# A change to a kernel

A Trainium2 kernel in raw Bass. Each change is traced through the code before it is run; then its result is given, and at the end why.

## The inputs

From the reference program:

~~~python
kernel_name = 'mk_prb_d2_jaxref_r8_58c9eb'
~~~

The reference program's inputs, by name, type and shape:

~~~text
L0_attn_hidden_states: float32 [2, 1024, 128]
L0_attn_q_w: float32 [768, 128]
L0_attn_k_w: float32 [768, 128]
L0_attn_v_w: float32 [192, 128]
L0_attn_a_w: float32 [6, 128]
L0_attn_b_w: float32 [6, 128]
L0_attn_g_w: float32 [192, 128]
L0_attn_o_w: float32 [128, 192]
L0_attn_conv_q_w: float32 [768, 4]
L0_attn_conv_k_w: float32 [768, 4]
L0_attn_conv_v_w: float32 [192, 4]
L0_attn_A_log: float32 [6]
L0_attn_dt_bias: float32 [6]
L0_attn_norm_weight: float32 [192]
L0_ffn_Wqkv: float32 [6, 128, 3072]
L0_ffn_q_scale: float32 [6, 64]
L0_ffn_k_scale: float32 [6, 64]
L0_ffn_Wo: float32 [6, 1024, 128]
L0_ffn_ln_g: float32 [6, 128]
L0_ffn_ln_b: float32 [6, 128]
L0_ffn_W1: float32 [6, 128, 682]
L0_ffn_b1: float32 [6, 682]
L0_ffn_W2: float32 [6, 341, 128]
L0_ffn_b2: float32 [6, 128]
L1_attn_Wq: float32 [128, 128]
L1_attn_bq: float32 [128]
L1_attn_Wk: float32 [128, 128]
L1_attn_bk: float32 [128]
L1_attn_Wv: float32 [128, 128]
L1_attn_bv: float32 [128]
L1_attn_Wo: float32 [128, 128]
L1_attn_bo: float32 [128]
L1_ffn_col_emb: float32 [16, 128]
L1_ffn_gate_w1: float32 [128, 64]
L1_ffn_gate_b1: float32 [64]
L1_ffn_gate_w2: float32 [64, 16]
L1_ffn_gate_b2: float32 [16]
L1_ffn_W_cols: float32 [16, 128, 32]
L1_ffn_b_cols: float32 [16, 32]
L1_ffn_proj_w: float32 [512, 128]
L1_ffn_proj_b: float32 [128]
L1_ffn_ln_g: float32 [128]
L1_ffn_ln_b: float32 [128]
~~~

## The kernel

This version passes the check below. Parts that the changes do not touch are left out, as marked.

~~~python
from contextlib import ExitStack
from dataclasses import dataclass
import numpy as np
import concourse.bass as bass
from concourse import mybir
F32 = mybir.dt.float32
BF16 = mybir.dt.bfloat16
I32 = mybir.dt.int32
ALU = mybir.AluOpType
ACT = mybir.ActivationFunctionType
AX = mybir.AxisListType.X
P = 128
BATCH, SEQ, D = 2, 1024, 128
# ... lines 14 to 19 left out
    def sb(name, shape, dt=F32):
        return ctx.enter_context(nc.sbuf_tensor(name, shape, dt))
    def ps(name, shape, dt=F32):
        return ctx.enter_context(nc.psum_tensor(name, shape, dt))
    def sem(name):
        taken.append(nc.alloc_semaphore(name))
        return taken[-1]
# ... lines 27 to 45 left out
        last = eng.tensor_tensor(y, tmp, y, ALU.mult)
# ... lines 47 to 49 left out
def normalise(nc, x, xn, xnT, ident, tag, begin_loads):
    GT = 4
    with ExitStack() as ctx:
        sb, ps, sem = buffers(nc, ctx)
# ... lines 54 to 58 left out
        st_rdy, mv_rdy, rs_rdy, xn_rdy, tp_done, xnT_rdy, tick = (sem(f"{tag}_{s}") for s in (
# ... lines 60 to 65 left out
        def _(dve):
# ... lines 67 to 73 left out
            dve.wait_ge(rs_rdy, RSQRT_STEPS)
# ... lines 75 to 86 left out
        def _(act):
            for g in range(NT // GT):
                act.wait_ge(tp_done, g + 1)
                act.activation(xnT(GT * g, GT), tp[g % 2][:].rearrange("p t q -> p (t q)"), ACT.Copy).then_inc(xnT_rdy, 1)
# ... lines 91 to 105 left out
        sb, ps, sem = buffers(nc, ctx)
# ... lines 107 to 162 left out
def delta_inputs(nc, ident, xnT, qT, kT, vT, gate, beta, rinv, decay, weights, kept):
    beta, logdecay = beta
    with ExitStack() as ctx:
        sb, ps, sem = buffers(nc, ctx)
# ... lines 167 to 184 left out
        zab_ps, sums = small[:, 0:NT * 2 * GH], small[:, NT * 2 * GH:NT * 2 * GH + 3 * SMALL]
# ... lines 186 to 233 left out
        def _(pe):
# ... lines 235 to 243 left out
            def sum_squares(b, head):
# ... lines 245 to 247 left out
                for c in range(SEQ // 512):
                    mm = pe.matmul(norms[c][0:2 * GH, :], unit[:, 2 * GH - 1 - head:4 * GH - 1 - head],
                                   sqd[head % 2][:, 512 * c:512 * c + 512], start=(head == 0), stop=(head == 2 * GH - 1),
                                   skip_group_check=True)
# ... lines 252 to 259 left out
            def rates():
                for t in range(NT):
                    mm = pe.matmul(zab_ps[:, 2 * GH * t:2 * GH * t + 2 * GH], token_tile(t), w_abg[:, 0:2 * GH], start=True, stop=True,
                                   skip_group_check=True)
# ... lines 264 to 295 left out
        def _(act):
# ... lines 297 to 316 left out
            act.activation(zab[:].rearrange("p t h -> p (t h)"), zab_ps, ACT.Copy).then_inc(ab_rdy, 1)
# ... lines 318 to 424 left out
def delta_chunks(nc, spare, ident, identb, kqT, vT, gate, beta, logdecay, rinv, decay, kept, dram):
    with ExitStack() as ctx:
        sb, ps, sem = buffers(nc, ctx)
# ... lines 428 to 470 left out
        def has(m):
            return 0 <= m < UNITS
# ... lines 473 to 477 left out
        def half(a):
# ... lines 479 to 481 left out
        def heads(bank, n=P, k=HALF, at=0):
# ... lines 483 to 516 left out
        def _(pe):
# ... lines 518 to 537 left out
            def decays(m, a):
# ... lines 539 to 541 left out
                bank = heads(g_ps[1 - a])
# ... lines 543 to 560 left out
            def lower4(m):
                pe.wait_ge(ic_rdy, m + 1)
                for h in range(GH):
                    for g in range(P // TILE):
                        r = strip(g)
                        mm = pe.matmul(u4_ps[r, h, :], amt[m % AMT][r, h, 0, r], ic[m % 2][r, h, 0:BLK], start=True, stop=True,
                                       skip_group_check=True)
                mm.then_inc(u_done, 1)
            def left4(m):
                pe.wait_ge(u_rdy, 3 * m + 1)
                pe.wait_ge(ttf_rdy, m)
                for h in range(GH):
                    for g in range(P // TILE):
                        r = strip(g)
                        pe.matmul(w4_ps[r, h, :], icT[m % 2][r, h, :], u4[r, h, 0:BLK], start=True, stop=True, skip_group_check=True)
                        mm = pe.matmul(w4T_ps[r, h, :], u4[r, h, :], icT[m % 2][r, h, BLK:TILE], start=True, stop=True,
                                       skip_group_check=True)
# ... lines 578 to 585 left out
            def left5(m):
                pe.wait_ge(u_rdy, 3 * m + 2)
                for h in range(GH):
                    pe.matmul(w5_ps[strip(1), h, :], icT[m % 2][strip(1), h, :], u5[strip(1), h, :], start=True, stop=True,
                              skip_group_check=True)
# ... lines 591 to 594 left out
            def lower6(m):
                pe.wait_ge(t_rdy, 2 * m + 2)
                pe.wait_ge(up_rdy, m + 1)
                for h in range(GH):
                    mm = pe.matmul(u6_ps[P // 2:P, h, :], amt[m % AMT][0:P // 2, h, 0, P // 2:P], upper[:, h, :], start=True, stop=True,
                                   skip_group_check=True)
                mm.then_inc(u_done, 1)
            def left6(m):
                pe.wait_ge(u_rdy, 3 * m + 3)
                pe.wait_ge(tt_rdy, m + 1)
                for h in range(GH):
                    mm = pe.matmul(w6_ps[0:P // 2, h, :], u6[P // 2:P, h, :], invT[m % 2][P // 2:P, h, P // 2:P], start=True, stop=True,
                                   skip_group_check=True)
# ... lines 608 to 619 left out
            def solve(m, a):
                pe.wait_ge(r_rdy, m + 1)
                pe.wait_ge(ttf_rdy, m + 1)
                for h in range(HALF * a, HALF * a + HALF):
                    mm = pe.matmul(s_ps[:, HV * h:HV * h + WIDE * HV], invT[m % 2][:, h, :], rhs[:, h:h + WIDE, :], start=True, stop=True,
                                   skip_group_check=True)
                mm.then_inc(x_done, 1)
            def to_state(m, p):
# ... lines 628 to 632 left out
                else:
                    pe.wait_ge(kn_rdy, 2 * m + 2)
                    for h in range(GH):
                        c = VD + HV * h
                        mm = pe.matmul(s_ps[:, c:c + WIDE * HV], kn[:, h, :], xd[:, h:h + WIDE, :], start=True, stop=True,
                                       skip_group_check=True)
# ... lines 639 to 679 left out
        def _(act):
            def keep_lower4(m):
                act.wait_ge(u_done, 3 * m + 1)
                act.activation(u4[:, :, 0:BLK], u4_ps, ACT.Copy, scale=second[:, 1:2]).then_inc(u_rdy, 1)
            def keep_upper(m):
                act.wait_ge(t_rdy, 2 * m + 1)
                act.activation(upper[strip(0), :, 0:TILE], ic[m % 2][strip(0)], ACT.Copy)
                act.activation(upper[strip(1), :, TILE:2 * TILE], ic[m % 2][strip(1)], ACT.Copy).then_inc(up_rdy, 1)
# ... lines 688 to 698 left out
            def keep_lower6(m):
                act.wait_ge(u_done, 3 * m + 3)
                act.activation(u6[P // 2:P], u6_ps[P // 2:P], ACT.Copy).then_inc(u_rdy, 1)
            def keep_keys(m, a):
# ... lines 703 to 705 left out
                act.activation(kn[:, half(a), :], heads(g_ps[1 - a]), ACT.Copy).then_inc(kn_rdy, 1)
            def decay_factors(m, a):
# ... lines 708 to 710 left out
                act.activation(gt[:, half(a), :], heads(g_ps[1 - a]), ACT.Exp).then_inc(gt_rdy, 1)
# ... lines 712 to 836 left out
        def _(pool):
# ... lines 838 to 861 left out
            def scale_gate(m):
                t = place(m)[1]
                tile = gate[:, t, :].rearrange("p (h v) -> p h v", h=GH)
                pool.tensor_tensor(tile, tile, rinv[:, 0:GH, t:t + 1].to_broadcast([P, GH, HV]), ALU.mult).then_inc(scaled, 1)
# ... lines 866 to 886 left out
def pack_delta_weights(q_w, k_w, v_w, a_w, b_w, g_w, o_w, conv_q_w, conv_k_w, conv_v_w):
# ... lines 888 to 893 left out
    return (w_qkv, w_abg, np.ascontiguousarray(conv.reshape(NBLK, P, KCONV).transpose(1, 0, 2)),
            np.ascontiguousarray(wo.reshape(len(VB), P, D).transpose(1, 0, 2)))
DEPTH, HEADS, DH, WIN = 6, 16, 64, 32
INNER = HEADS * DH
DFF = int(D * 4 * 2 / 3)
HP = HEADS // 2
NWIN = P // WIN
FB = [(0, 128), (128, 128), (256, DFF - 256)]
C_QKV, C_V, C_WO = 0, 2 * INNER, 3 * INNER
C_W1 = C_WO + HP * D
C_W2 = C_W1 + 2 * DFF
C_B1 = C_W2 + len(FB) * D
# ... lines 906 to 909 left out
TILES = DEPTH * NT
GT = 4
GROUPS = TILES // GT
FIRST_SLOT, LAST_SLOT = -3, TILES + 5
RN = 2 * HEADS + GT
NEWTON = 14
def group_at(n, offset):
    k, r = divmod(n - 5 - offset, GT)
    return k if r == 0 and 0 <= k < GROUPS else None
def vw_loads(m):
    return 8 if m % TB else 6
VW_TOTAL = [sum(vw_loads(i) for i in range(m + 1)) * 16 for m in range(TILES)]
PAIR = 2
OUT_UNITS = NT // PAIR
def local_layers(nc, x, h0, og, ident, identb, dram):
    with ExitStack() as ctx:
        sb, ps, sem = buffers(nc, ctx)
        H = sb("l_H", [P, BATCH, SEQ + 1])
        wts = [sb(f"l_wts{i}", [P, NWC]) for i in range(2)]
        scales = [sb(f"l_scales{i}", [P, 4, DH]) for i in range(2)]
        tab = [sb(f"l_tab{i}", [P, 4, TB, DH]) for i in range(2)]
        maskb = sb("l_maskb", [P, 2, 2 * WIN], BF16)
# ... lines 932 to 938 left out
        qT = [sb(f"l_qT{i}", [P, HP, P]) for i in range(2)]
        kT = sb("l_kT", [P, HP, WIN + 2 * P])
        vn = [sb(f"l_vn{i}", [P, 2, 512]) for i in range(2)]
        vw = [sb(f"l_vw{i}", [P, NWIN, 512]) for i in range(2)]
        mx = sb("l_mx", [P, HEADS])
        rs = [sb(f"l_rs{i}", [P, HEADS]) for i in range(2)]
# ... lines 945 to 951 stand in the diff
        mv = sb("l_mv", [P, GT, 2])
        shift = sb("l_shift", [P, GT])
        xn = sb("l_xn", [P, GT, D])
# ... lines 955 to 962 left out
        o_wo = oT[:, 0:len(VB), :]
        o_sq = [sd[:, 3 * i:3 * i + 3, :].rearrange("p a k -> p (a k)") for i in range(2)]
        o_oT = [pT[:, 4 * i:4 * i + 4, :].rearrange("p (k c) q -> p k c q", k=PAIR) for i in range(2)]
# ... lines 966 to 968 left out
        S = ps("l_S", [P, HEADS, 2 * WIN])
        T = [ps(f"l_T{i}", [P, 512]) for i in range(2)]
        O = [ps(f"l_O{i}", [P, 512]) for i in range(2)]
        o_tp = [T[i][:].rearrange("p (k c q) -> p k c q", k=PAIR, c=len(VB)) for i in range(2)]
        o_yp = [bank.rearrange("p (t d) -> p t d", d=D) for bank in (
            S[:, 0:HP, :].rearrange("p a k -> p (a k)"), S[:, HP:HEADS, :].rearrange("p a k -> p (a k)"), O[0][:], O[1][:])]
        (o_ld, x_ld, wo_rdy, ms_rdy, rs_step, o_turned, o_oT_rdy, o_y_done, o_x_rdy, o_tick) = (sem("o_" + n) for n in (
            "ld", "x_ld", "wo_rdy", "ms_rdy", "rs_step", "turned", "oT_rdy", "y_done", "x_rdy", "tick"))
# ... lines 977 to 980 left out
        init = sem("l_init")
        h0_done, h0_rdy = sem("l_h0_done"), sem("l_h0_rdy")
        tab_rdy = sem("l_tab_rdy")
# ... lines 984 to 994 stand in the diff
            "g_done", "gl_rdy", "a_done", "u_rdy", "f_done", "f_rdy", "edge_rdy", "side_rdy"))
        shift_rdy = sem("l_shift_rdy")
        back_done, back_rdy = sem("l_back_done"), sem("l_back_rdy")
# ... lines 998 to 1008 left out
        def has(m):
            return 0 <= m < TILES
        @block.sync
        def _(sp):
# ... lines 1013 to 1017 left out
            def tables(layer):
                sp.dma_start(tab[layer % 2][:], dram["l_tables"]).then_inc(tab_ld[layer % 2], 16)
                sp.dma_start(scales[layer % 2][:].rearrange("p a d -> p (a d)"),
                             dram["l_scales"][layer:layer + 1].broadcast_to([P, 4 * DH])).then_inc(tab_ld[layer % 2], 16)
            def spread_values(m):
                p = m % 2
                sp.wait_ge(v_rdy, 2 * m + 2)
                if m >= 2:
                    sp.wait_ge(pv_done, m - 1)
                else:
                    sp.wait_ge(init, 2)
                for e in range(2):
                    r = DH * e
                    if m % TB:
                        sp.dma_start(vw[p][r:r + WIN, 0, :], vn[1 - p][P - WIN:P, e, :]).then_inc(vw_rdy, 16)
                    sp.dma_start(vw[p][r + WIN:r + DH, 0, :], vn[p][0:WIN, e, :]).then_inc(vw_rdy, 16)
                    sp.dma_start(vw[p][r:r + DH, 2, :], vn[p][WIN:WIN + DH, e, :]).then_inc(vw_rdy, 16)
                    if e == 0:
                        sp.dma_start(vw[p][r:r + DH, 3, :], vn[p][DH:P, e, :]).then_inc(vw_rdy, 16)
                    else:
                        sp.dma_start(vw[p][r:r + DH, 1, :], vn[p][0:DH, e, :]).then_inc(vw_rdy, 16)
# ... lines 1039 to 1062 left out
        def _(pe):
# ... lines 1064 to 1079 left out
                          start=True, stop=True).then_inc(pq_done, 1)
            def project_v(m):
                if m == 0:
                    pe.wait_ge(w_ld[0], w_need(0))
# ... lines 1084 to 1090 stand in the diff
                              start=True, stop=True).then_inc(v_done, 1)
            def masks(m):
                pe.wait_ge(sd_rdy, m)
                if m == 0:
                    pe.wait_ge(const_ld, 16)
                for e in range(2):
                    pe.matmul(S[:, HP * e:HP * e + HP, :], identb[:],
                              maskb[:, (1 if m % TB == 0 else 0):(2 if m % TB == 0 else 1), :].to_broadcast([P, HP, 2 * WIN]),
                              start=True, stop=False, skip_group_check=True)
            def scores(m, pairs):
                p = m % 2
                if pairs[0] == 0:
                    pe.wait_ge(qkT_rdy, 4 * m + 4)
                    if p == 0:
                        pe.wait_ge(kc_rdy, m // 2 + 1)
                for pair in pairs:
                    for wd in range(NWIN):
                        for e in range(2):
                            r = slice(DH * e, DH * e + DH)
                            last = pe.matmul(S[WIN * wd:WIN * wd + WIN, HP * e + pair, :],
                                             qT[p][r, pair, WIN * wd:WIN * wd + WIN],
                                             kT[r, pair, P * p + WIN * wd:P * p + WIN * wd + 2 * WIN],
                                             start=False, stop=True, skip_group_check=True)
                if pairs[-1] == HP - 1:
# ... lines 1115 to 1125 stand in the diff
                    last = pe.transpose(T[half][:, P * i:P * i + P], pn[m % 2][:, 4 * half + i, :, :].rearrange("p e k -> p (e k)"), ident[:])
# ... lines 1127 to 1137 stand in the diff
                    pe.wait_ge(gl_rdy, 3 * group_at(n, 3) + 3)
                    pe.wait_ge(u_rdy, 3 * group_at(n, 3) + 1)
                if group_at(n, 4) is not None:
# ... lines 1141 to 1168 stand in the diff
                    if m >= 2:
                        pe.wait_ge(pT_rdy, 2 * (m - 2) + 2)
                    elif m == 1:
                        pe.wait_ge(qkT_rdy, c + 3)
                else:
                    pe.wait_ge(qkT_rdy, 4 * m + c - 1)
                for i in range(4):
                    last = pe.transpose(T[c % 2][:, P * i:P * i + P], qk[:, c, P * i:P * i + P], ident[:])
# ... lines 1177 to 1182 stand in the diff
                last.then_inc(y_done, 1)
            def bank_free(n, bank):
# ... lines 1185 to 1191 stand in the diff
                if group_at(n, 4) is not None:
                    pe.wait_ge(f_rdy, group_at(n, 4) + 1)
                bank_free(n, 0)
                for i in range(GT):
                    last = pe.transpose(O[0][:, P * i:P * i + P], H[:, b, c + P * i:c + P * i + P], ident[:])
                last.then_inc(x_done, 1)
            def turn_norm(n, k):
                pe.wait_ge(xn_rdy, k + 1)
                bank_free(n, 0)
                for i in range(GT):
                    last = pe.transpose(O[0][:, P * i:P * i + P], xn[:, i, :], ident[:])
                last.then_inc(xnT_done, 1)
            def gates(k, i):
                c0, cn = FB[i]
                c = C_W1 + DFF + c0
                pe.matmul(O[i % 2][0:cn, :], wts[(k // 4) % 2][:, c:c + cn], xnT[:], start=True, stop=True).then_inc(g_done, 1)
            def linears(k, i):
                c0, cn = FB[i]
                c = C_W1 + c0
                pe.matmul(O[(i + 1) % 2][0:cn, :], wts[(k // 4) % 2][:, c:c + cn], xnT[:], start=True, stop=True).then_inc(a_done, 1)
# ... lines 1212 to 1250 left out
            for n in range(FIRST_SLOT, LAST_SLOT + 1):
# ... lines 1252 to 1310 left out
                if group_at(n, 4) is not None and group_at(n, 4) >= GROUPS - 4:
                    turn_back(n, group_at(n, 4))
                if has(n + 3):
                    project(n + 3, 0)
# ... lines 1315 to 1322 stand in the diff
                i = 4 * m + j
                act.wait_ge(pq_done, i + 1)
                if i >= 2:
                    act.wait_ge(ss_rdy, i - 1)
                act.activation(sq[:, j % 2, :], A[j % 2][:], ACT.Square).then_inc(sq_rdy, 1)
            def keep_pT(m, half):
                act.wait_ge(pT_done, 2 * m + 2 - half)
                if m >= 1:
                    act.wait_ge(pv_done, m)
                act.activation(pT[:, 4 * half:4 * half + 4, :].rearrange("p a q -> p (a q)"), T[half][:], ACT.Copy).then_inc(pT_rdy, 1)
            def exps(m):
# ... lines 1334 to 1348 stand in the diff
                src = T[c % 2][:].rearrange("p (a q) -> p a q", q=P)
                if c < 2:
                    if m >= 2:
                        act.wait_ge(s_done, m - 1)
                    dst = qT[p][:, 4 * c:4 * c + 4, :]
                else:
                    if m >= 1:
                        act.wait_ge(s_done, m)
                    dst = kT[:, 4 * (c - 2):4 * (c - 2) + 4, WIN + P * p:WIN + P * p + P]
                act.activation(dst, src, ACT.Copy).then_inc(qkT_rdy, 1)
            def keep_v(m):
                if m >= 2:
                    act.wait_ge(pv_done, m - 1)
                if m >= 1:
                    act.wait_ge(vw_rdy, VW_TOTAL[m - 1])
                for e in range(2):
                    act.wait_ge(v_done, 2 * m + e + 1)
                    act.activation(vn[m % 2][:, e, :], O[e][:], ACT.Copy).then_inc(v_rdy, 1)
            def keep_x(k):
                act.wait_ge(x_done, k + 1)
                act.wait_ge(xn_rdy, k)
                act.activation(xt[:].rearrange("p a d -> p (a d)"), O[0][:], ACT.Copy).then_inc(x_rdy, 1)
            def keep_norm(k):
# ... lines 1372 to 1374 left out
                act.activation(xnT[:], O[0][:], ACT.Identity, scale=w[:, C_LN:C_LN + 1], bias=w[:, C_LN + 1:C_LN + 2]).then_inc(xnT_rdy, 1)
# ... lines 1376 to 1389 left out
            for g in range(4):
                b, c = group_cols(g)
                act.wait_ge(h0_done, g + 1)
                act.activation(H[0:DH, b, c:c + 512], banks[g][0:DH, :], ACT.Copy).then_inc(h0_rdy, 1)
# ... lines 1394 to 1402 left out
            for n in range(FIRST_SLOT, LAST_SLOT + 1):
# ... lines 1404 to 1417 left out
                if has(n + 2):
                    square(n + 2, 2)
                if n == -2:
# ... lines 1421 to 1426 stand in the diff
                    keep_qkT(n + 1, 0)
                    keep_qkT(n + 1, 1)
                if has(n + 2):
# ... lines 1430 to 1442 left out
                    keep_norm(k)
                if has(n + 3):
                    square(n + 3, 0)
# ... lines 1446 to 1453 stand in the diff
                i, p, t = 4 * m + j, m % 2, m % TB
                table = tab[(m // NT) % 2]
                src = A[j % 2][:]
# ... lines 1457 to 1464 left out
                dve.tensor_tensor(rot_a[p][:, j, :].rearrange("p (a d) -> p a d", d=DH), src.rearrange("p (a d) -> p a d", d=DH),
                                  table[:, a, t:t + 1, :].to_broadcast([P, 8, DH]), ALU.mult)
# ... lines 1467 to 1470 left out
                dve.tensor_tensor(rot_b[:, j, :].rearrange("p (a e d) -> p a e d", a=8, e=2), swapped,
                                  sins.to_broadcast([P, 8, 2, DH // 2]), ALU.mult).then_inc(rope_rdy, 1)
                if j == 0 and m >= 2:
                    dve.wait_ge(rn_rdy, m - 1)
                dve.tensor_reduce(ss[p][:, 8 * j:8 * j + 8], sq[:, j % 2, :].rearrange("p (a d) -> p a d", d=DH),
                                  AX, ALU.add).then_inc(ss_rdy, 1)
            def soft_shift(m):
                dve.wait_ge(s_done, m + 1)
                dve.tensor_reduce(mx[:], S[:], AX, ALU.max).then_inc(mx_rdy, 1)
                dve.wait_ge(mx_rdy, m + 1)
                if m >= 1:
                    dve.wait_ge(e_rdy, m)
                dve.tensor_tensor(sd[:], S[:], mx[:].rearrange("p (a o) -> p a o", o=1).to_broadcast([P, HEADS, 2 * WIN]),
                                  ALU.subtract).then_inc(sd_rdy, 1)
            def sums(m):
                dve.wait_ge(e_rdy, m + 1)
                dve.tensor_reduce(rs[m % 2][:].rearrange("p (e a) -> p e a", e=2), pn[m % 2][:].rearrange("p a e k -> p e a k"), AX,
# ... lines 1488 to 1502 stand in the diff
                dve.tensor_tensor(H[0:DH, b, c:c + P], T[0][0:DH, 0:P], H[0:DH, b, c:c + P], ALU.add)
                dve.tensor_tensor(H[DH:P, b, c + 1:c + 1 + P], T[0][DH:P, 0:P], H[DH:P, b, c + 1:c + 1 + P], ALU.add).then_inc(h_rdy, 1)
            def moments(n, k):
# ... lines 1506 to 1515 left out
            def edge_back(k):
                if k % 2 == 1 and k < GROUPS - 4:
# ... lines 1518 to 1520 left out
                    dve.tensor_copy(H[DH:P, b, c:c + 1], edge[DH:P, :]).then_inc(side_rdy, 1)
            def normed(n, k):
                r = rn[(n - 1) % 2][:, 2 * HEADS:]
                dve.wait_ge(rn_rdy, n + 2 if has(n + 1) else TILES + k - GROUPS + 3)
# ... lines 1525 to 1532 left out
            def feed_back(k):
                b, c = group_cols(k)
                b2 = wts[(k // 4) % 2][:, C_B2:C_B2 + 1]
                up, low = slice(0, DH), slice(DH, P)
# ... lines 1537 to 1553 left out
            def result(k):
# ... lines 1555 to 1558 left out
                dve.tensor_tensor(part, O[1][:], part, ALU.add).then_inc(back_rdy, 1)
# ... lines 1560 to 1569 left out
            for g in range(4):
                b, c = group_cols(g)
                dve.wait_ge(h0_done, g + 1)
                dve.tensor_copy(H[DH:P, b, c + 1:c + 513], banks[g][DH:P, :]).then_inc(h0_rdy, 1)
# ... lines 1574 to 1580 left out
            for n in range(FIRST_SLOT, LAST_SLOT + 1):
# ... lines 1582 to 1598 left out
                if has(n + 2):
                    rope(n + 2, 2)
                if n == -1:
                    dve.wait_ge(x_ld, 16)
# ... lines 1603 to 1614 stand in the diff
                if group_at(n, 4) is not None and group_at(n, 4) >= GROUPS - 4:
                    result(group_at(n, 4))
            dve.wait_ge(back_rdy, 4)
        @block.gpsimd
        def _(pool):
# ... lines 1620 to 1622 left out
            def scale(m):
                p = m % 2
                pool.wait_ge(rn_rdy, m + 1)
                for j in range(4):
# ... lines 1627 to 1629 left out
                    pool.tensor_tensor(qk[:, j, :].rearrange("p (a d) -> p a d", d=DH),
                                       rot_a[p][:, j, :].rearrange("p (a d) -> p a d", d=DH),
                                       rn[p][:, 8 * j:8 * j + 8].rearrange("p (a o) -> p a o", o=1).to_broadcast([P, 8, DH]),
                                       ALU.mult).then_inc(qk_rdy, 1)
            def keys_before(m):
                if m >= 2:
                    pool.wait_ge(s_done, m - 1)
                if m % TB == 0:
                    pool.memset(kT[:, :, 0:WIN], 0.0).then_inc(kc_rdy, 1)
                else:
                    pool.wait_ge(qkT_rdy, 4 * m)
                    pool.tensor_copy(kT[:, :, 0:WIN], kT[:, :, 2 * P:2 * P + WIN]).then_inc(kc_rdy, 1)
# ... lines 1642 to 1677 left out
            def table(layer, a):
                pool.wait_ge(tab_ld[layer % 2], 32 * (layer // 2 + 1))
                pool.tensor_tensor(tab[layer % 2][:, a, :, :], tab[layer % 2][:, a, :, :],
                                   scales[layer % 2][:, a:a + 1, :].to_broadcast([P, TB, DH]), ALU.mult).then_inc(tab_rdy, 1)
# ... lines 1682 to 1691 left out
            for n in range(FIRST_SLOT, LAST_SLOT + 1):
# ... lines 1693 to 1703 left out
                if n >= 0 and 2 <= t < 6 and layer < DEPTH:
                    table(layer, t - 2)
def local_layer_constants():
    half = np.arange(0, DH, 2, dtype=np.float32)
    inv_freq = (np.float32(1.0) / np.float32(10000.0) ** (half / np.float32(DH))).astype(np.float32)
    pos = np.arange(SEQ, dtype=np.float32)
    freqs = np.concatenate([pos[:, None] * inv_freq[None, :]] * 2, -1)
    base = (half + np.float32(0.4 * DH)) / np.float32(1.4 * DH)
    power = (pos - SEQ // 2) / np.float32(WIN // 2)
    scale = np.concatenate([base[None, :] ** power[:, None]] * 2, -1).astype(np.float32)
    cos, sin = np.cos(freqs), np.sin(freqs)
    sign = np.where(np.arange(DH) < DH // 2, -1, 1).astype(np.float32)
    tabs = np.stack([cos * scale * 8.0, sin * sign * scale * 8.0, cos / scale, sin * sign / scale])
    tables = tabs.reshape(4, TB, P, DH).transpose(2, 0, 1, 3).astype(np.float32)
    i, j = np.arange(P)[:, None, None] % WIN, np.arange(2 * WIN)[None, None, :]
    out = (j < i) | (j > i + WIN)
    first = (np.arange(2)[None, :, None] == 1) & (np.arange(P)[:, None, None] < WIN) & (j < WIN)
    mask = np.where(out | first, np.float32(NEG), np.float32(0))
    return np.ascontiguousarray(tables), np.ascontiguousarray(mask)
def pack_local_weights(Wqkv, q_scale, k_scale, Wo, ln_g, ln_b, W1, b1, W2, b2):
# ... lines 1724 to 1730 stand in the diff
        wts[:, 0:cn, C_W2 + D * f:C_W2 + D * f + D] = W2[:, c0:c0 + cn]
        wts[:, 0:cn, C_B1 + f] = b1[:, DFF + c0:DFF + c0 + cn]
        wts[:, 0:cn, C_B1 + 3 + f] = b1[:, c0:c0 + cn]
    wts[:, :, C_LN], wts[:, :, C_LN + 1], wts[:, :, C_B2] = ln_g, ln_b, b2
    swap = lambda s: np.concatenate([s[:, DH // 2:], s[:, :DH // 2]], 1)
    scales = np.concatenate([q_scale, swap(q_scale), k_scale, swap(k_scale)], 1)
    return wts, np.ascontiguousarray(scales)
AH, AD = 16, D // 16
SPAN = 3 * P
QUADS, GROUP = 4, 4
VW, VS = 32, 16
RING = 3
def windowed_attention(nc, x, xn, xnT, ident, dram, load_mixture):
    with ExitStack() as ctx:
        sb, ps, sem = buffers(nc, ctx)
        w = sb("a_w", [P, 2 * QUADS + 1, D])
        wo = sb("a_wo", [P, D])
        bias = sb("a_bias", [P, 2 * QUADS])
        bias_q = sb("a_bias_q", [P, QUADS])
        row_b = sb("a_row_b", [P, 2, D])
# ... lines 1751 to 1756 left out
        pT = [sb(f"a_pT{i}", [P, AH, SPAN]) for i in range(RING)]
        oS = sb("a_oS", [P, 512])
        inv = sb("a_inv", [P, AH])
        on = sb("a_on", [P, D])
        onT = sb("a_onT", [P, P])
        (w_ld, init, bo_rdy, bq_rdy, proj_done, q_rdy, k_rdy, v_done, v_rdy, s_done, mx_rdy, nm_done, qa_rdy, t_done, p_rdy, sel_rdy,
         pv_done, oS_rdy, ot_done, inv_rdy, on_rdy, onT_done, onT_rdy, y_done, x_rdy) = (sem("a_" + s) for s in (
# ... lines 1764 to 1771 left out
        def load_weights(sp):
            for dst, name in loads:
                sp.dma_start(dst, dram[name]).then_inc(w_ld, 16)
            sp.dma_start(row_b[:].rearrange("p a d -> p (a d)"), dram["a_row_b"].broadcast_to([P, 2 * D])).then_inc(w_ld, 16)
# ... lines 1776 to 1782 left out
        def has(t):
            return 0 <= t < NT
# ... lines 1785 to 1796 left out
        def _(pe):
            def scores(t, h):
                j, g = h // GROUP, h % GROUP
                r, n = slice(VW * g, VW * g + VW), AH * t + h
                if n >= BANKS:
                    pe.wait_ge(mx_rdy, n - BANKS + 1)
# ... lines 1803 to 1807 left out
                mm.then_inc(s_done, 1)
# ... lines 1809 to 1821 left out
            def turn_maxima(t):
                pe.wait_ge(mx_rdy, AH * t + AH)
# ... lines 1824 to 1828 left out
            def values(t, quads):
# ... lines 1830 to 1833 left out
                for j in quads:
                    for a in range(lo, hi + 1):
                        for g in range(GROUP):
                            h = GROUP * j + g
                            q0 = P * (1 - a)
                            mm = pe.matmul(o_ps[VW * g:VW * g + VW, P * j:P * j + P], v[:, t + a, VS * h:VS * h + VW],
                                           pT[(t + a) % RING][:, h, q0:q0 + P], start=(a == lo), stop=(a == hi),
                                           skip_group_check=True)
                mm.then_inc(pv_done, 1)
            def turn_out(t):
                pe.wait_ge(oS_rdy, t + 1)
# ... lines 1845 to 1848 left out
            def turn_heads(t):
                pe.wait_ge(on_rdy, t + 1)
                pe.transpose(o_ps[:, 0:P], on[:], ident[:]).then_inc(onT_done, 1)
            def project_out(t):
                pe.wait_ge(onT_rdy, t + 1)
                pe.matmul(o_ps[:, P:P + D], onT[:], wo[:], start=True, stop=True).then_inc(y_done, 1)
# ... lines 1855 to 1862 left out
            for c in range(NC):
                if c >= 2:
                    pe.wait_ge(v_rdy, c - 1)
                for k in range(4):
                    t = 4 * c + k
                    mm = pe.matmul(t_ps[c % 2][:, P * k:P * k + P], xnT[:, P * t:P * t + P], w[:, 2 * QUADS, :], start=True, stop=True,
                                   skip_group_check=True)
# ... lines 1870 to 1904 left out
        def _(act):
# ... lines 1906 to 1911 left out
            def weights(t, h):
                c0, c1 = cols(t)
                if t >= RING:
                    past = t - RING
                    act.wait_ge(pv_done, 2 * (past + near(past)[1]) + (1 if h < AH // 2 else 2))
                act.wait_ge(t_done, AH * t + h + 1)
                act.activation(pT[t % RING][:, h, c0:c1], t_ps[(AH * t + h) % BANKS][:, c0:c1], ACT.Exp).then_inc(p_rdy, 1)
            def keep_out(t):
                act.wait_ge(pv_done, 2 * t + 2)
                act.wait_ge(ot_done, t)
                act.activation(oS[:], o_ps[:], ACT.Copy).then_inc(oS_rdy, 1)
            def keep_heads(t):
                act.wait_ge(onT_done, t + 1)
                act.wait_ge(y_done, t)
                act.activation(onT[:], o_ps[:, 0:P], ACT.Copy).then_inc(onT_rdy, 1)
# ... lines 1927 to 1935 left out
        def _(dve):
            def maxima(t, h):
# ... lines 1938 to 1940 left out
                dve.wait_ge(s_done, n + 1)
                if t >= 2 and h == 0:
                    dve.wait_ge(nm_done, t - 1)
                if n >= 2:
                    dve.wait_ge(mx_rdy, n - 1)
                dve.tensor_tensor_reduce(junk[n % 2][:, c0:c1], s_ps[n % BANKS][:, c0:c1], mask[:, c0:c1], -1.0, 3.0e38, ALU.add, ALU.min,
                                         accum_out=negmax[t % 2][:, j, VW * g + AD:VW * g + AD + 1]).then_inc(mx_rdy, 1)
# ... lines 1948 to 1951 left out
            def divide(t):
                heads = m_ps[:].rearrange("q (h e) -> q h e", h=AH)
                dve.wait_ge(ot_done, t + 1)
                dve.reciprocal(inv[:], heads[:, :, AD]).then_inc(inv_rdy, 1)
                dve.wait_ge(inv_rdy, t + 1)
                dve.wait_ge(onT_done, t)
                dve.tensor_tensor(on[:].rearrange("q (h e) -> q h e", h=AH), heads[:, :, 0:AD],
                                  inv[:].rearrange("q (h o) -> q h o", o=1).to_broadcast([P, AH, AD]), ALU.mult).then_inc(on_rdy, 1)
            def add(t):
                dve.wait_ge(y_done, t + 1)
                dve.tensor_tensor(x[:, t, :], o_ps[:, P:P + D], x[:, t, :], ALU.add).then_inc(x_rdy, 1)
# ... lines 1963 to 1991 left out
        def _(pool):
            pool.memset(v[:], 1.0).then_inc(init, 1)
            pool.wait_ge(w_ld, LOADED)
            pool.tensor_tensor(x[:], x[:], row_b[:, 1:2, :].to_broadcast([P, NT, D]), ALU.add).then_inc(bo_rdy, 1)
# ... lines 1996 to 2041 left out
def mixture_weights(nc, ctx, dram):
    sb, ps, sem = buffers(nc, ctx)
# ... lines 2044 to 2053 left out
    def load(sp):
# ... lines 2055 to 2058 left out
        sp.dma_start(rows[:].rearrange("p a d -> p (a d)"), dram["m_rows"].broadcast_to([P, 3 * D])).then_inc(loaded, 16)
    return Mixture(w, pw, gw1, gw2, bcol, rows, emb, spread, order, loaded, load)
def column_mixture(nc, x, xn, xnT, ident, dram, mixture):
    with ExitStack() as ctx:
        sb, ps, sem = buffers(nc, ctx)
# ... lines 2064 to 2109 left out
        def _(pe):
# ... lines 2111 to 2124 left out
            def mix(g):
# ... lines 2126 to 2133 left out
                mm.then_inc(y_done, 1)
# ... lines 2135 to 2139 left out
            pe.transpose(yp[0][:, 0:NCOL], emb[:], ident[0:NCOL, 0:NCOL]).then_inc(embT_done, 1)
# ... lines 2141 to 2164 left out
        def _(act):
# ... lines 2166 to 2177 left out
            act.activation(embT[:], yp[0][:, 0:NCOL], ACT.Copy).then_inc(embT_rdy, 1)
# ... lines 2179 to 2186 left out
            for g in range(NG):
                act.wait_ge(wT_done, g + 1)
                act.activation(wT[:, 512 * g:512 * g + 512], gp[g][:], ACT.Copy).then_inc(wT_rdy, 1)
# ... lines 2190 to 2194 left out
        def _(dve):
# ... lines 2196 to 2242 left out
            def take(g):
                s = slice(4 * g, 4 * g + 4)
                dve.wait_ge(y_done, g + 1)
                dve.wait_ge(biased, 1)
                dve.tensor_tensor(y[:, s, :], yp[g % 2][:].rearrange("p (t d) -> p t d", d=D), xn[:, s, :], ALU.add).then_inc(y_rdy, 1)
# ... lines 2248 to 2309 left out
def program(nc, dram):
    with ExitStack() as ctx:
        sb, ps, sem = buffers(nc, ctx)
        x = sb("x", [P, NT, D])
        xn = sb("xn", [P, NT, D])
        ident = sb("ident", [P, P])
# ... lines 2316 to 2370 left out
~~~

## The check

Each version is built for the chip and then run in the instruction-level simulator with its race detector on. The run must end, and the outputs must be finite and agree with the reference within bounds. A version can fail by a data race, a semaphore race, a deadlock, NaN or inf, wrong values, a read of memory that it has not written, or a refusal by the build. The simulator fills memory that was never written with NaN and refuses most reads of bytes that still belong to an earlier tile. The race detector takes semaphore waits and drains, with what follows from them, as order. Queue order serves between TensorE's matmuls and transposes, except in the row-tile case below; on another engine it does not order a compute instruction's write after an earlier compute instruction's read, whatever the distance. It also counts as data races, when nothing orders them, two engines on one PSUM bank and 32-partition quadrant, reads included; two matmuls from different row tiles of one tiling mode into one bank and quadrant; and two Pool instructions in which different Q7 cores both read or both write the same 16 partitions, the cores being counted from each operand's start partition. A wait on an engine's compute instruction covers its earlier compute instructions. Most reads of SBUF or PSUM bytes last written under another tensor's name are refused, padding included.

## Change 1, to the kernel above

~~~diff
--- before.py
+++ after.py
@@ -945,7 +945,6 @@
         sd = sb("l_sd", [P, HEADS, 2 * WIN])
         pn = [sb(f"l_pn{i}", [P, HP, 2, 2 * WIN]) for i in range(2)]
         pT = sb("l_pT", [P, HP, P])
-        oS = sb("l_oS", [P, 2, 512])
         oT = sb("l_oT", [P, HP, P])
         xt = sb("l_xt", [P, GT, D])
         st = sb("l_st", [P, GT, 6])
@@ -984,11 +983,11 @@
         pq_done, sq_rdy, ss_rdy, rope_rdy, rot_rdy = (sem("l_" + s) for s in ("pq_done", "sq_rdy", "ss_rdy", "rope_rdy", "rot_rdy"))
         rn_step, rn_rdy, qk_rdy, qkT_done, qkT_rdy, kc_rdy = (sem("l_" + s) for s in (
             "rn_step", "rn_rdy", "qk_rdy", "qkT_done", "qkT_rdy", "kc_rdy"))
-        s_done, mx_rdy, sd_rdy, e_rdy, rs_sum, rs_rdy = (sem("l_" + s) for s in (
-            "s_done", "mx_rdy", "sd_rdy", "e_rdy", "rs_sum", "rs_rdy"))
+        s_done, mx_rdy, sd_rdy, e_rdy, rs_sum, rs_rdy, pn_rdy = (sem("l_" + s) for s in (
+            "s_done", "mx_rdy", "sd_rdy", "e_rdy", "rs_sum", "rs_rdy", "pn_rdy"))
         v_done, v_rdy, vw_rdy = (sem("l_" + s) for s in ("v_done", "v_rdy", "vw_rdy"))
-        pT_done, pT_rdy, pv_done, oS_rdy, oT_done, oT_rdy, y_done, h_rdy = (sem("l_" + s) for s in (
-            "pT_done", "pT_rdy", "pv_done", "oS_rdy", "oT_done", "oT_rdy", "y_done", "h_rdy"))
+        pT_done, pT_rdy, pv_done, oT_rdy, y_done, h_rdy = (sem("l_" + s) for s in (
+            "pT_done", "pT_rdy", "pv_done", "oT_rdy", "y_done", "h_rdy"))
         x_done, x_rdy, st_rdy, mv_rdy, var_rdy, xn_rdy, xnT_done, xnT_rdy = (sem("l_" + s) for s in (
             "x_done", "x_rdy", "st_rdy", "mv_rdy", "var_rdy", "xn_rdy", "xnT_done", "xnT_rdy"))
         g_done, gl_rdy, a_done, u_rdy, f_done, f_rdy, edge_rdy, side_rdy = (sem("l_" + s) for s in (
@@ -1084,7 +1083,7 @@
                     pe.wait_ge(o_x_rdy, NT)
                 for e in range(2):
                     if m >= 2:
-                        pe.wait_ge(oS_rdy, 2 * (m - 2) + e + 1)
+                        pe.wait_ge(oT_rdy, 2 * (m - 2) + e + 1)
                     elif m == 1:
                         pe.wait_ge(v_rdy, e + 1)
                     pe.matmul(O[e][:], cols(m), w_of(m)[:, C_V + 512 * e:C_V + 512 * e + 512],
@@ -1115,11 +1114,8 @@
                     last.then_inc(s_done, 1)
             def turn_probs(m, half):
                 if half == 1:
-                    pe.wait_ge(e_rdy, m + 1)
-                    if m >= 1:
-                        pe.wait_ge(oT_rdy, 2 * m)
-                    else:
-                        pe.wait_ge(qkT_rdy, 8)
+                    pe.wait_ge(pn_rdy, m + 1)
+                    pe.wait_ge(qkT_rdy, 4 * min(m + 2, TILES))
                 elif m >= 1:
                     pe.wait_ge(h_rdy, m)
                 for i in range(4):
@@ -1127,11 +1123,10 @@
                 last.then_inc(pT_done, 1)
             def values(m):
                 p, n = m % 2, m + 1
-                pe.wait_ge(pT_rdy, 2 * m + 2)
                 pe.wait_ge(vw_rdy, VW_TOTAL[m])
                 pe.wait_ge(v_rdy, 2 * min(n, TILES - 1) + 2)
                 if n == TILES:
-                    pe.wait_ge(oS_rdy, 2 * m)
+                    pe.wait_ge(oT_rdy, 2 * m)
                 if group_at(n, 1) is not None:
                     pe.wait_ge(x_rdy, group_at(n, 1) + 1)
                 if group_at(n, 3) is not None:
@@ -1141,28 +1136,22 @@
                     pe.wait_ge(f_rdy, group_at(n, 4) + 1)
                 if group_at(n, 5) is not None and group_at(n, 5) >= GROUPS - 4:
                     pe.wait_ge(back_rdy, group_at(n, 5) - (GROUPS - 4) + 1)
-                for pair in range(HP):
-                    for wd in range(NWIN):
-                        for e in range(2):
-                            r = slice(DH * e, DH * e + DH)
-                            if (wd, e) == (1, 0) or (wd, e) == (3, 1):
-                                keys = vn[p][r, e, DH * pair:DH * pair + DH]
-                            else:
-                                keys = vw[p][r, wd, DH * pair:DH * pair + DH]
-                            last = pe.matmul(O[e][WIN * wd:WIN * wd + WIN, DH * pair:DH * pair + DH],
-                                             pT[r, pair, WIN * wd:WIN * wd + WIN], keys, start=True, stop=True,
-                                             skip_group_check=True)
+                for half in (1, 0):
+                    pe.wait_ge(pT_rdy, 2 * m + 2 - half)
+                    for two in range(2):
+                        for wd in range(NWIN):
+                            for pair in (4 * half + 2 * two, 4 * half + 2 * two + 1):
+                                bank = pair % 2
+                                for e in range(2):
+                                    r, up = slice(DH * e, DH * e + DH), DH * (e if bank == 0 else 1 - e)
+                                    if (wd, e) == (1, 0) or (wd, e) == (3, 1):
+                                        keys = vn[p][r, e, DH * pair:DH * pair + DH]
+                                    else:
+                                        keys = vw[p][r, wd, DH * pair:DH * pair + DH]
+                                    at = P * (pair // 2) + WIN * wd
+                                    last = pe.matmul(O[bank][up:up + DH, at:at + WIN], keys, pT[r, pair, WIN * wd:WIN * wd + WIN],
+                                                     start=True, stop=True, skip_group_check=True)
                 last.then_inc(pv_done, 1)
-            def turn_outputs(m):
-                pe.wait_ge(oS_rdy, 2 * m + 2)
-                for half in range(2):
-                    if m + 2 < TILES:
-                        pe.wait_ge(qkT_rdy, 4 * (m + 2) + half + 3)
-                    else:
-                        pe.wait_ge(pT_rdy, 2 * m + 2)
-                    for i in range(4):
-                        last = pe.transpose(T[half][:, P * i:P * i + P], oS[:, half, P * i:P * i + P], ident[:])
-                    last.then_inc(oT_done, 1)
             def turn_qk(m, c):
                 pe.wait_ge(qk_rdy, 4 * m + c + 1)
                 if c < 2:
@@ -1177,6 +1166,7 @@
                 last.then_inc(qkT_done, 1)
             def output(m):
                 pe.wait_ge(oT_rdy, 2 * m + 2)
+                pe.wait_ge(qkT_rdy, min(4 * (m + 2) + 3, 4 * TILES))
                 for two in range(HP):
                     last = pe.matmul(T[0][:, 0:P], w_of(m)[:, C_WO + D * two:C_WO + D * two + D], oT[:, two, :],
                                      start=(two == 0), stop=(two == HP - 1))
@@ -1185,7 +1175,7 @@
                 if has(n + 1):
                     pe.wait_ge(v_rdy, 2 * (n + 1) + bank + 1)
                 else:
-                    pe.wait_ge(oS_rdy, 2 * min(n, TILES) - 1 + bank)
+                    pe.wait_ge(oT_rdy, 2 * min(n, TILES) - 1 + bank)
             def group_in(n, k):
                 b, c = group_cols(k)
                 pe.wait_ge(h_rdy, GT * k + GT)
@@ -1315,8 +1305,6 @@
                 if n == -3:
                     project_delta(0)
                     project_delta(1)
-                if has(n - 1):
-                    turn_outputs(n - 1)
         @block.scalar
         def _(act):
             def square(m, j):
@@ -1334,15 +1322,14 @@
                 act.wait_ge(sd_rdy, m + 1)
                 if m >= 2:
                     act.wait_ge(pT_done, 2 * (m - 1))
-                    act.wait_ge(rs_sum, m - 1)
                 act.activation(pn[m % 2][:].rearrange("p a e k -> p e a k"), sd[:].rearrange("p (e a) k -> p e a k", e=2),
                                ACT.Exp).then_inc(e_rdy, 1)
             def keep_oT(m):
                 if m >= 1:
                     act.wait_ge(y_done, m)
+                act.wait_ge(pv_done, m + 1)
                 for half in range(2):
-                    act.wait_ge(oT_done, 2 * m + half + 1)
-                    act.activation(oT[:, 4 * half:4 * half + 4, :].rearrange("p a q -> p (a q)"), T[half][:], ACT.Copy).then_inc(oT_rdy, 1)
+                    act.activation(oT[:, 4 * half:4 * half + 4, :].rearrange("p a q -> p (a q)"), O[half][:], ACT.Copy).then_inc(oT_rdy, 1)
             def keep_qkT(m, c):
                 p = m % 2
                 act.wait_ge(qkT_done, 4 * m + c + 1)
@@ -1421,6 +1408,8 @@
                     keep_delta(5)
                 if has(n):
                     exps(n)
+                if has(n - 1):
+                    keep_oT(n - 1)
                 if group_at(n, 2) is not None:
                     normed(n, group_at(n, 2))
                 if has(n + 1):
@@ -1446,8 +1435,6 @@
                 if n == -3:
                     keep_delta(2)
                     keep_delta(3)
-                if has(n - 1):
-                    keep_oT(n - 1)
         @block.vector
         def _(dve):
             def rope(m, j):
@@ -1488,15 +1475,11 @@
                                   ALU.add).then_inc(rs_sum, 1)
                 dve.wait_ge(rs_sum, m + 1)
                 dve.reciprocal(rs[m % 2][:], rs[m % 2][:]).then_inc(rs_rdy, 1)
-            def keep_outputs(m):
-                dve.wait_ge(pv_done, m + 1)
+            def divide(m):
+                pn_of = pn[m % 2][:].rearrange("p a e k -> p e a k")
                 dve.wait_ge(rs_rdy, m + 1)
-                if m >= 1:
-                    dve.wait_ge(oT_done, 2 * m)
-                for e in range(2):
-                    dve.tensor_tensor(oS[:, e, :].rearrange("p (a d) -> p a d", d=DH), O[e][:].rearrange("p (a d) -> p a d", d=DH),
-                                      rs[m % 2][:, HP * e:HP * e + HP].rearrange("p (a o) -> p a o", o=1).to_broadcast([P, HP, DH]),
-                                      ALU.mult).then_inc(oS_rdy, 1)
+                dve.tensor_tensor(pn_of, pn_of, rs[m % 2][:].rearrange("p (e a o) -> p e a o", e=2, o=1).to_broadcast([P, 2, HP, 2 * WIN]),
+                                  ALU.mult).then_inc(pn_rdy, 1)
             def add_back(m):
                 b, c = (m % NT) // TB, P * (m % TB)
                 dve.wait_ge(y_done, m + 1)
@@ -1603,12 +1586,12 @@
                     dve.wait_ge(rs_step, RSQRT_STEPS)
                     for t in range(NT):
                         add_delta(t)
-                if has(n - 1):
-                    keep_outputs(n - 1)
                 if has(n):
                     sums(n)
                 if has(n + 2):
                     rope(n + 2, 3)
+                if has(n):
+                    divide(n)
                 if group_at(n, 3) is not None:
                     product(group_at(n, 3), 1)
                     product(group_at(n, 3), 2)
@@ -1724,7 +1707,8 @@
     wts = np.zeros((DEPTH, P, NWC), np.float32)
     wts[:, :, C_QKV:C_V] = Wqkv[:, :, 0:2 * INNER]
     wts[:, :, C_V:C_WO] = Wqkv[:, :, 2 * INNER:].reshape(DEPTH, P, HP, 2, DH).transpose(0, 1, 3, 2, 4).reshape(DEPTH, P, INNER)
-    Wo = Wo.reshape(DEPTH, HP, 2, DH, D).transpose(0, 2, 1, 3, 4)
+    Wo = Wo.reshape(DEPTH, HP, 2, DH, D)
+    Wo = np.concatenate([Wo[:, 0::2], Wo[:, 1::2, ::-1]], 1)
     wts[:, :, C_WO:C_W1] = Wo.reshape(DEPTH, HP, P, D).transpose(0, 2, 1, 3).reshape(DEPTH, P, HP * D)
     wts[:, :, C_W1:C_W2] = W1
     for f, (c0, cn) in enumerate(FB):
~~~

### Trace

**Step 1, the hunks in order.**
- `oS` goes, which frees 4 KiB per partition.
- Semaphores: `pn_rdy` is new; `oS_rdy` and `oT_done` go.
- `project_v` waits `oT_rdy` in place of `oS_rdy` for banks `O[e]`.
- `turn_probs(m, 1)` waits `pn_rdy` and `qkT_rdy` for `T[1]`.
- `values` swaps operands: `keys` is stationary, `pT` moves, and outputs go to `O[bank][up:up + DH, at:at + WIN]`. The `pT_rdy` wait is split by half.
- `turn_outputs` goes. `output` gains a `qkT_rdy` wait for `T[0]`; `bank_free` uses `oT_rdy`.
- `exps` loses `rs_sum`. `keep_oT` reads `O[half]` after `pv_done` and moves up the ACT loop.
- DVE: `keep_outputs` goes and `divide` scales `pn` in place.
- `Wo` is packed in another order.

**Step 2, layout.** Does the output order match the new weights? For pair 2, e=1: bank 0, up=64, at=128+32wd. `keep_oT` puts bank 0, block 1 into `oT[:, 1, :]`, so head 2·2+1 sits in partitions 64–127. The weights: `Wo[:, 0::2]` gives block 1 = pair 2, e natural, so partitions 64–127 carry e=1. For pair 5, e=1: bank 1, up=0, block 2, hence `oT[:, 6, :]`. `Wo[:, 1::2, ::-1]` gives index 4+2 = pair 5, with e=1 first. V is packed e-major, so `vn[p][r, e, DH * pair:...]` is head 2·pair+e, the same head. Each output element is the sum over 64 keys of keys[k, d]·pT[k, q], the transposed product. The values agree.

**Step 3, coverage of O.** Four even pairs fill 4×128 columns of bank 0, each by four windows of 32, on both 64-partition halves; the odd pairs do the same for bank 1. `O[half][:]` is fully written before `keep_oT` reads it.

**Step 4, row tiles.** The two e values contract over partitions 0–63 and 64–127, so they are different row tiles. Do both reach one bank and quadrant? Bank 0: e=0 writes quadrants 0–1, e=1 writes 2–3. Bank 1: `1 - e` gives e=0 quadrants 2–3 and e=1 quadrants 0–1. No bank-quadrant pair is shared, for any pair or window, so the flip is what avoids the collision. The Trainium skill's PSUM page says `first_mm` clears bits, not data; every product here is one complete matmul, so nothing accumulates across it. K=64, M=64, N=32 at starts 0 or 64 is legal; `keys` and `pT` share the slice `r`.

**Step 5, pn and rs.** `exps(m)` writes `pn[m%2]`; `sums(m)` waits `e_rdy`; `divide(m)` waits `rs_rdy` m+1, after `rs_sum` m+1, so the reduce's read has ended. The `(e a o)` view of `rs` matches the sums' `(e a)` order. Three free dimensions are already used by `rot_b`'s tensor_tensor.
Does losing `rs_sum` open `exps(m)` against `sums(m-2)`? `exps(2)` waits `pT_done` 2, from both `turn_probs(0)` halves; those follow `pn_rdy` 1, from `divide(0)`, which follows `sums(0)`. Ordered.
Does `sums(m)` overwrite `rs[m%2]` while `divide(m-2)` reads it on the same engine? Queue order is not enough, but `e_rdy` m+1 comes from `exps(m)`, which waited that same chain. Ordered too.

**Step 6, T[1].** Old `turn_probs(m, 1)` needed `oT_rdy` 2m, from `turn_outputs(m-1)`, last in slot m; so `turn_probs(m)` is in slot m+1, after all of `turn_qk(m+1)`. The new wait 4(m+2) counts `keep_qkT` through (m+1, 3). m=0 gives 8, as before; m=TILES-1 caps at 4·TILES, which is reachable. `divide(m)` belongs to DVE slot m, so `pn_rdy` m+1 does not need a later PE slot.

**Step 7, T[0].** `output(m)` in slot m+2 follows `turn_qk(m+2, 2)`; its wait 4(m+2)+3 counts the `keep_qkT(m+2, 2)` read. Tiles TILES-2 and TILES-1 cap at 4·TILES, with the `turn_probs` readers behind `oT_rdy`, `pv_done` and `pT_rdy`. `turn_probs(m, 0)` waits `h_rdy` m, so `add_back(m-1)` has read `T[0]`. For m=0 the half-1 wait of 8 precedes it on PE, provided half 1 is issued first, as `2 * m + 2 - half` implies.

**Step 8, O ownership.** `project_v(m)` e waits 2(m-2)+e+1: `keep_oT(m-2)` half e. `values(m)` waits `v_rdy` of tile m+1, so the bank was copied out first. At n=TILES, `oT_rdy` 2·(TILES-1) covers both halves of TILES-2. `bank_free` at n=TILES-1, bank 0: 2·TILES-3 = 2(TILES-2)+1. Every index counts the intended read.
`oT` also holds `o_wo` early on. `keep_oT(0)` now waits `pv_done` 1, which comes after the delta projections on PE, so those reads are over.

**Step 9, ACT order and deadlock.** `keep_oT(n-1)` now sits before `keep_qkT(n+1, 0)`, and it waits on `values(n-1)`. Are all ACT producers for `values(n-1)` earlier on ACT? `turn_qk(n+1, 0)` waits `pT_rdy` 2n, so `keep_pT(n-1)` must precede `keep_qkT(n+1, 0)`. Between `square(n + 2, 2)` and that call every line is printed and none is `keep_pT`, so it is before `exps(n)`. `keep_v(n)` belongs to slot n-1, and `y_done` n-1 needs `output(n-2)`, which `turn_probs(n-1, 0)` already needs through `h_rdy`.
At least two places remain unseen: where ACT makes the three `gl_rdy` increments, and whether PE issues `turn_qk(n+1, 2)`, which needs `keep_qkT(n+1, 0)`, before `values(n-1)`. Either could close a cycle; those loop lines are left out. DVE's printed order (old `keep_outputs(n-1)` before `sums(n)`, `product(k, 1)` after) fits `values` being early, but does not prove it.

**Step 10, lost waits.** DVE no longer waits `pv_done` or `oT_done`. `soft_shift` still waits `s_done` and `add_back` still waits `y_done`, both on PE completions each tile, so DVE rewrites of buffers that PE reads stay behind PE work from earlier slots. `keep_pT(m)` still waits `pv_done` m before rewriting `pT`. Splitting the `pT_rdy` wait reads pairs 4–7 at 2m+1, which is half 1 if ACT keeps that half first, as `pT_done` 2m+1 for half 1 suggests. `oT_rdy`, `qkT_rdy` and `pn_rdy` each have one incrementing engine in the printed lines.

**Step 11, forecast.** No printed line yields a fault. The largest residual is a cycle through the moved `keep_oT` by unseen loop lines. The riskiest new access is the two row tiles writing both `O` banks; `up = DH * (e if bank == 0 else 1 - e)` closes it, and the `Wo` reversal matches. The version is expected to pass, with deadlock as the main alternative.

Verdict before the run: it passes the check (chance of passing: 77 in 100).

### Result

The version passed the check. It also gave the right result on a Trainium2 chip.

## Why change 1 passed

A near version failed with a data race:

~~~text
PsumBankConflict: PSUM bank conflict (core 0): PE WRITE(l_O1) and the earlier PE WRITE(l_O1) both use PSUM bank 7, partitions 64-95, and nothing orders them: the earlier instruction is PE instruction #3036 and engine PE is only synchronized with PE instructions through #3029. PSUM collision: two Tensor Engine matmuls from different row tiles (stationary operands at SBUF partitions 64 and 0, tiling mode 64x64) write the same PSUM bank quadrant (partitions 64-127 and 64-127) without ordering. The PE array runs different row tiles of one tiling mode concurrently; on trn2 this is NRT error 1004 (PSUM_COLLISION) at 4 or more fp32 columns per matmul and silently wrong sums at 1-2 columns.
[cut]
~~~

From that version to this one (the hunks that bear on the fault; 7 others are left out):

~~~diff
--- before.py
+++ after.py
@@ -917,6 +917,4 @@
     k, r = divmod(n - 5 - offset, GT)
     return k if r == 0 and 0 <= k < GROUPS else None
-def head_side(pair, e):
-    return e if pair % 2 == 0 else 1 - e
 def vw_loads(m):
     return 8 if m % TB else 6
@@ -1144,14 +1142,15 @@
                         for wd in range(NWIN):
                             for pair in (4 * half + 2 * two, 4 * half + 2 * two + 1):
+                                bank = pair % 2
                                 for e in range(2):
-                                    r, up = slice(DH * e, DH * e + DH), DH * head_side(pair, e)
+                                    r, up = slice(DH * e, DH * e + DH), DH * (e if bank == 0 else 1 - e)
                                     if (wd, e) == (1, 0) or (wd, e) == (3, 1):
                                         keys = vn[p][r, e, DH * pair:DH * pair + DH]
                                     else:
                                         keys = vw[p][r, wd, DH * pair:DH * pair + DH]
-                                    at = P * (pair - 4 * half) + WIN * wd
-                                    last = pe.matmul(O[half][up:up + DH, at:at + WIN], keys, pT[r, pair, WIN * wd:WIN * wd + WIN],
+                                    at = P * (pair // 2) + WIN * wd
+                                    last = pe.matmul(O[bank][up:up + DH, at:at + WIN], keys, pT[r, pair, WIN * wd:WIN * wd + WIN],
                                                      start=True, stop=True, skip_group_check=True)
-                    last.then_inc(pv_done, 1)
+                last.then_inc(pv_done, 1)
             def turn_qk(m, c):
                 pe.wait_ge(qk_rdy, 4 * m + c + 1)
~~~

`values` runs row tiles at partitions 0 and 64, since `r = slice(DH * e, DH * e + DH)` selects the rows of `keys` and `pT`. The PSUM page, the stated check and the message give one rule: two matmuls from different row tiles of one tiling mode may not write one bank and quadrant unordered; queue order does not help there.

Here `bank = pair % 2` picks the bank. In bank 0, e=0 always writes partitions 0–63 and e=1 writes 64–127; in bank 1 the sides swap for every pair. Each bank half therefore belongs to one row tile. An adjacent even and odd pair uses all four row and column combinations, but in two banks.

The near version had the same flip, through `head_side(pair, e)`, yet wrote `O[half]`, so even and odd pairs shared a bank. With half 1, pair 4 at e=1 (rows at 64) and pair 5 at e=0 (rows at 0) both write partitions 64–127 of `O[1]`. The message names just that: `l_O1`, stationary operands at 64 and 0, both outputs 64–127. Pairs 4 and 5 are likely; it gives only #3036 and the #3029 limit. `at` and the `Wo` concatenation follow the new banking and keep values aligned.

The trace in hindsight. The forecast was right. Step 4 decided it: its list of quadrants per bank is correct. Its reason is false: "so the flip is what avoids the collision". The near version has the flip and collides; with no flip, e alone would fix the side and no quadrant would be shared in either banking (not run). What keeps the flip safe is `bank = pair % 2`. Step 11 repeats the slip by crediting `up = DH * (e if bank == 0 else 1 - e)` alone.

Step 9 left two doubts on omitted loop lines, the `gl_rdy` increments and the place of `turn_qk(n+1, 2)`; the pass settles that no deadlock follows. Steps 7 and 10 guessed that half 1 comes first, and the run found no fault there.

To carry over. When a change moves matmul outputs among PSUM banks and partition halves, list for every bank and quadrant which row tiles of one tiling mode write it across all loop indices, pairs included, and require one row tile for each unless a wait or an explicit drain separates them.
